# A change to a kernel

A Trainium2 kernel in Tile for eight cores. Each change is traced through the code before it is run; then its result is given, and at the end why.

## The inputs

From the reference program:

~~~python
kernel_name = 'mk_flamingo_gated_d1_seqx_r8_0db9f5'
~~~

The reference program's inputs, by name, type and shape, before any split over the cores:

~~~text
x: bfloat16 [32, 64, 512]
ctx_4096: bfloat16 [32, 64, 512]
g_xattn: bfloat16 [1]
g_ffn: bfloat16 [1]
L0_xattn_Wq: bfloat16 [512, 4096]
L0_xattn_Wk: bfloat16 [512, 512]
L0_xattn_Wv: bfloat16 [512, 512]
L0_xattn_Wo: bfloat16 [4096, 512]
L0_ffn_router_w: bfloat16 [512, 16]
L0_ffn_router_b: bfloat16 [16]
L0_ffn_router_bias: bfloat16 [16]
L0_ffn_ew1: bfloat16 [16, 512, 128]
L0_ffn_eb1: bfloat16 [16, 128]
L0_ffn_ew2: bfloat16 [16, 512, 128]
L0_ffn_eb2: bfloat16 [16, 128]
L0_ffn_ew3: bfloat16 [16, 128, 512]
L0_ffn_eb3: bfloat16 [16, 512]
L0_ffn_sw1: bfloat16 [512, 256]
L0_ffn_sb1: bfloat16 [256]
L0_ffn_sw2: bfloat16 [512, 256]
L0_ffn_sb2: bfloat16 [256]
L0_ffn_sw3: bfloat16 [256, 512]
L0_ffn_sb3: bfloat16 [512]
~~~

## The kernel

This version passes the check below.

~~~python
import math
from concourse import bass, mybir
from concourse.libnrt import (
    PhysicalAddress,
    get_dma_mask_from_physical,
    logical_to_physical_core_id,
)
from concourse.masks import make_identity
BF = mybir.dt.bfloat16
F32 = mybir.dt.float32
ALU = mybir.AluOpType
ACT = mybir.ActivationFunctionType
AX = mybir.AxisListType
D = 512
KT = 4
NB = 4
NG = 4
NH = 8
E = 16
EPS = 1e-5
SCALE = 1.0 / math.sqrt(128.0)
def input_shard_spec():
    ax = ("core_a", "core_b", "hbm")
    return {"x": (ax, None, None), "ctx_4096": (ax, None, None)}
def kernel(tc, ins, outs):
    nc = tc.nc
    ins = {n: v[tuple(slice(None) for _ in v.shape)] for n, v in ins.items()}
    x, ctx = ins["x"], ins["ctx_4096"]
    out = outs[0][:, :, :]
    xf = x.rearrange("(i b) s d -> i (b s) d", i=2)
    cf = ctx.rearrange("(i b) s d -> i (b s) d", i=2)
    outf = out.rearrange("(r i b) s d -> r i (b s) d", r=8, i=2)
    import contextlib
    with contextlib.ExitStack() as st:
        cp = st.enter_context(tc.sbuf_pool(name="const", bufs=1))
        wp = st.enter_context(tc.sbuf_pool(name="work", bufs=3))
        ps = st.enter_context(tc.psum_pool(name="ps", bufs=1))
        ms = st.enter_context(tc.manual_schedule(engines={
            mybir.EngineType.PE, mybir.EngineType.Activation, mybir.EngineType.DVE, mybir.EngineType.SP}))
        nc.scalar.preload_act_table_set("natural_log_exp_and_others")
        ident = cp.tile([128, 128], BF, name="ident")
        make_identity(nc, ident[:])
        eps = cp.tile([128, 1], F32, name="eps")
        nc.vector.memset(eps[:], EPS)
        x_sb = cp.tile([128, 2, D], BF, name="x_sb")
        c_sb = cp.tile([128, 2, D], BF, name="c_sb")
        nc.sync.dma_start(out=x_sb[:, 0, :], in_=xf[0])
        nc.scalar.dma_start(out=x_sb[:, 1, :], in_=xf[1])
        nc.sync.dma_start(out=c_sb[:, 0, :], in_=cf[0])
        nc.scalar.dma_start(out=c_sb[:, 1, :], in_=cf[1])
        wk = cp.tile([128, KT, D], BF, name="wk")
        wv = cp.tile([128, KT, D], BF, name="wv")
        wq_d = ins["L0_xattn_Wq"].rearrange("(p k) n -> p k n", k=KT)
        wo_d = ins["L0_xattn_Wo"].rearrange("(g h p) n -> g p h n", g=NG, p=128)
        wqp = [cp.tile([128, 2, KT, NH * 128], BF, name=f"wq{j}", tag=f"wq{j}") for j in range(2)]
        wq = [wqp[g // 2][:, g % 2] for g in range(NG)]
        wo = [cp.tile([128, NH, D], BF, name=f"wo{g}") for g in range(NG)]
        def load_q(g):
            nc.sync.dma_start(out=wq[g], in_=wq_d[:, :, g * 1024:(g + 1) * 1024])
        def load_o(g):
            nc.sync.dma_start(out=wo[g][:], in_=wo_d[g])
        nc.sync.dma_start(out=wk[:], in_=ins["L0_xattn_Wk"].rearrange("(p k) n -> p k n", k=KT))
        for z in range(2):
            nc.sync.dma_start(out=wq[0][:, :, z * 512:(z + 1) * 512], in_=wq_d[:, :, z * 512:(z + 1) * 512])
        nc.sync.dma_start(out=wv[:], in_=ins["L0_xattn_Wv"].rearrange("(p k) n -> p k n", k=KT))
        for g in range(1, NG):
            load_q(g)
        for g in range(NG):
            load_o(g)
        brow = cp.tile([36, 128], BF, name="brow")
        nc.gpsimd.dma_start(out=brow[0:16, :], in_=ins["L0_ffn_eb1"])
        nc.gpsimd.dma_start(out=brow[16:32, :], in_=ins["L0_ffn_eb2"])
        nc.gpsimd.dma_start(out=brow[32:34, :], in_=ins["L0_ffn_sb1"].rearrange("(a p) -> a p", p=128))
        nc.gpsimd.dma_start(out=brow[34:36, :], in_=ins["L0_ffn_sb2"].rearrange("(a p) -> a p", p=128))
        b3 = cp.tile([17, D], BF, name="b3")
        nc.gpsimd.dma_start(out=b3[0:16, :], in_=ins["L0_ffn_eb3"])
        nc.gpsimd.dma_start(out=b3[16:17, :], in_=ins["L0_ffn_sb3"].unsqueeze(0))
        rw = cp.tile([128, KT, E], BF, name="rw")
        nc.gpsimd.dma_start(out=rw[:], in_=ins["L0_ffn_router_w"].rearrange("(p k) n -> p k n", k=KT))
        rbb = cp.tile([128, 2, E], BF, name="rbb")
        nc.gpsimd.dma_start(out=rbb[:, 0, :], in_=ins["L0_ffn_router_b"].partition_broadcast(128))
        nc.gpsimd.dma_start(out=rbb[:, 1, :], in_=ins["L0_ffn_router_bias"].partition_broadcast(128))
        gg = cp.tile([128, 2], BF, name="gg")
        nc.gpsimd.dma_start(out=gg[:, 0:1], in_=ins["g_xattn"].partition_broadcast(128))
        nc.gpsimd.dma_start(out=gg[:, 1:2], in_=ins["g_ffn"].partition_broadcast(128))
        sw1 = cp.tile([128, KT, 256], BF, name="sw1")
        sw2 = cp.tile([128, KT, 256], BF, name="sw2")
        sw3 = cp.tile([128, 2, D], BF, name="sw3")
        nc.sync.dma_start(out=sw1[:], in_=ins["L0_ffn_sw1"].rearrange("(p k) n -> p k n", k=KT))
        nc.sync.dma_start(out=sw2[:], in_=ins["L0_ffn_sw2"].rearrange("(p k) n -> p k n", k=KT))
        nc.sync.dma_start(out=sw3[:], in_=ins["L0_ffn_sw3"].rearrange("(a p) n -> p a n", p=128))
        ew1, ew2, ew3 = [], [], []
        for q in range(4):
            a = cp.tile([128, 4, KT, 128], BF, name=f"ew1_{q}")
            b = cp.tile([128, 4, KT, 128], BF, name=f"ew2_{q}")
            c = cp.tile([128, 4, D], BF, name=f"ew3_{q}")
            es = slice(4 * q, 4 * q + 4)
            nc.sync.dma_start(out=a[:], in_=ins["L0_ffn_ew1"][es].rearrange("e (p k) n -> p e k n", k=KT))
            nc.sync.dma_start(out=b[:], in_=ins["L0_ffn_ew2"][es].rearrange("e (p k) n -> p e k n", k=KT))
            nc.sync.dma_start(out=c[:], in_=ins["L0_ffn_ew3"][es].rearrange("e p n -> p e n"))
            ew1.append(a); ew2.append(b); ew3.append(c)
        def ln_stats(srcs, tag):
            n = len(srcs)
            mv = wp.tile([128, n, 2], F32, name=f"mv{tag}")
            for i, s in enumerate(srcs):
                stt = wp.tile([128, 6], F32, name=f"bst{tag}{i}", tag="bst")
                nc.vector.bn_stats(out=stt[:], in_=s)
                nc.vector.bn_aggr(out=mv[:, i, :], in_=stt[:])
            return mv
        def ln_rstd(mv, n, tag):
            rs = wp.tile([128, n], F32, name=f"rs{tag}")
            nc.scalar.activation(rs[:], mv[:, :, 1], ACT.Ln, bias=eps[:])
            nc.scalar.activation(rs[:], rs[:], ACT.Exp, scale=-0.5)
            return rs
        def ln_apply(src, dst, mv, rs, i):
            nc.vector.tensor_scalar(out=dst, in0=src, scalar1=mv[:, i, 0:1], scalar2=rs[:, i:i + 1], op0=ALU.subtract, op1=ALU.mult)
        hsT = cp.tile([128, KT, NB, 128], BF, name="hsT")
        def transpose_rows(src):
            pt = ps.tile([128, KT, 128], BF, name="pt", tag="T", bufs=2)
            sv = src.rearrange("p (c k) -> p k c", k=KT)
            for k in range(KT):
                nc.tensor.transpose(pt[:, k, :], sv[:, k, :], ident[:])
            return pt
        mvx = ln_stats([x_sb[:, i, :] for i in range(2)], "a")
        for i in range(2):
            pt = transpose_rows(c_sb[:, i, :])
            nc.scalar.copy(hsT[:, :, 2 * i:2 * i + 2, 0:64], pt[:].rearrange("p k (b s) -> p k b s", b=2))
        rsx = ln_rstd(mvx, 2, "a")
        xns = []
        for i in range(2):
            xn = wp.tile([128, D], BF, name=f"xn{i}", tag="xn", bufs=2)
            ln_apply(x_sb[:, i, :], xn[:], mvx, rsx, i)
            xns.append(xn)
        for i in range(2):
            pt = transpose_rows(xns[i][:])
            (nc.vector.tensor_copy if i == 0 else nc.scalar.copy)(
                hsT[:, :, 2 * i:2 * i + 2, 64:128], pt[:].rearrange("p k (b s) -> p k b s", b=2))
        kT = cp.tile([128, NG, NB, 128], BF, name="kT")
        vv = cp.tile([128, NB, D], BF, name="vv")
        qT = [cp.tile([128, NB, NH, 64], BF, name=f"qT{g}") for g in range(NG)]
        oT = cp.tile([128, NG, NH, 256], BF, name="oT")
        def k_proj(g):
            pk = ps.tile([128, D], F32, name="pk", tag="Q", bufs=2)
            for k in range(KT):
                nc.tensor.matmul(pk[:], wk[:, k, g * 128:(g + 1) * 128], hsT[:, k].rearrange("p b s -> p (b s)"), start=k == 0, stop=k == KT - 1)
            nc.vector.tensor_scalar_mul(kT[:, g].rearrange("p b s -> p (b s)"), pk[:], SCALE)
        def v_proj(b):
            pk = ps.tile([128, D], F32, name="pk", tag="Q", bufs=2)
            for k in range(KT):
                nc.tensor.matmul(pk[:], hsT[:, k, b, :], wv[:, k, :], start=k == 0, stop=k == KT - 1)
            nc.vector.tensor_copy(vv[:, b, :], pk[:])
        def q_proj(g, hp, on_dve=False, t=None):
            bs = slice(0, NB) if t is None else slice(2 * t, 2 * t + 2)
            nb = bs.stop - bs.start
            pq = ps.tile([128, 2, nb, 64], F32, name="pq", tag="Q", bufs=2)
            for hh in range(2):
                h = 2 * hp + hh
                for k in range(KT):
                    nc.tensor.matmul(pq[:, hh], wq[g][:, k, h * 128:(h + 1) * 128], hsT[:, k, bs, 64:128], start=k == 0, stop=k == KT - 1)
            dst = qT[g][:, bs, 2 * hp:2 * hp + 2, :].rearrange("p b h s -> p h b s")
            (nc.vector.tensor_copy if on_dve else nc.scalar.copy)(dst, pq[:])
        po = [ps.tile([128, D], F32, name=f"po{i}", tag="P", bufs=2) for i in range(2)]
        def o_proj(g, t, half):
            for h in range(4 * half, 4 * half + 4):
                nc.tensor.matmul(po[t][:], oT[:, g, h, t * 128:(t + 1) * 128], wo[g][:, h, :], start=g == 0 and h == 0, stop=g == 3 and h == 7)
        def s_stage(g, b):
            s_ps = ps.tile([128, 4, 128], F32, name="s_ps", tag="S", bufs=2)
            for j in range(4):
                nc.tensor.matmul(s_ps[:, j, :], qT[g][:, b, 2 * j:2 * j + 2, :].rearrange("p h s -> p (h s)"), kT[:, g, b, :], start=True, stop=True)
            nm = wp.tile([128, 4], F32, name="nm", tag="nm")
            nc.vector.tensor_reduce(out=nm[:], in_=s_ps[:], axis=AX.X, op=ALU.max, negate=True)
            p_sb = wp.tile([128, 4, 128], BF, name="p_sb", tag="p_sb")
            sm = wp.tile([128, 4], F32, name="sm", tag="sm")
            for j in range(4):
                nc.scalar.activation(p_sb[:, j, :], s_ps[:, j, :], ACT.Exp, bias=nm[:, j:j + 1], scale=1.0, accum_out=sm[:, j:j + 1])
            return p_sb, sm
        def norm_stage(p_sb, sm):
            ri = wp.tile([128, 4], F32, name="ri", tag="ri")
            nc.vector.reciprocal(ri[:], sm[:])
            pn = wp.tile([128, 4, 128], BF, name="pn", tag="pn", bufs=3)
            nc.gpsimd.tensor_mul(pn[:], p_sb[:], ri[:].unsqueeze(2).to_broadcast([128, 4, 128]))
            return pn
        def t_stage(pn):
            t_ps = ps.tile([128, 4, 128], BF, name="t_ps", tag="T", bufs=2)
            for j in range(4):
                nc.tensor.transpose(t_ps[:, j, :], pn[:, j, :], ident[:])
            pT = wp.tile([128, 4, 128], BF, name="pT", tag="pT", bufs=2)
            nc.vector.tensor_copy(pT[:], t_ps[:])
            return pT
        def av_stage(g, b, pT):
            o_ps = ps.tile([128, NH, 64], F32, name="o_ps", tag="T", bufs=2)
            nc.tensor.matmul(o_ps[:].rearrange("p h s -> p (h s)"), vv[:, b, g * 128:(g + 1) * 128], pT[:].rearrange("p j c -> p (j c)"), start=True, stop=True)
            nc.vector.tensor_copy(oT[:, g, :, b * 64:(b + 1) * 64], o_ps[:])
        x1 = cp.tile([128, 2, D], F32, name="x1")
        xT = cp.tile([128, 2, KT, 128], BF, name="xT")
        gT = cp.tile([17, 2, 128], BF, name="gT")
        tg = cp.tile([128, 2], F32, name="tg")
        nc.scalar.activation(tg[:], gg[:], ACT.Exp, scale=2.0)
        nc.vector.tensor_scalar_add(tg[:], tg[:], 1.0)
        nc.vector.reciprocal(tg[:], tg[:])
        nc.vector.tensor_scalar(out=tg[:], in0=tg[:], scalar1=-2.0, scalar2=1.0, op0=ALU.mult, op1=ALU.add)
        tie_i = cp.tile([128, E], mybir.dt.int32, name="tie_i")
        nc.gpsimd.iota(tie_i[:], pattern=[[1, E]], base=0, channel_multiplier=0)
        rbias = cp.tile([128, E], F32, name="rbias")
        nc.vector.tensor_copy(rbias[:], tie_i[:])
        nc.vector.scalar_tensor_tensor(out=rbias[:], in0=rbias[:], scalar=-5e-7, in1=rbb[:, 1, :], op0=ALU.mult, op1=ALU.add)
        g8 = cp.tile([128, 2, 8], F32, name="g8")
        nc.vector.memset(g8[:], -1e30)
        gate = cp.tile([128, 2, E + 1], BF, name="gate")
        nc.vector.memset(gate[:], 1.0)
        def chain(t):
            nc.vector.scalar_tensor_tensor(out=x1[:, t, :], in0=po[t][:], scalar=tg[:, 0:1], in1=x_sb[:, t, :], op0=ALU.mult, op1=ALU.add)
            yield
            mv = ln_stats([x1[:, t, :]], f"b{t}")
            rs = ln_rstd(mv, 1, f"b{t}")
            yield
            xn = wp.tile([128, D], BF, name=f"xm{t}", tag="xn", bufs=2)
            ln_apply(x1[:, t, :], xn[:], mv, rs, 0)
            yield
            pt = transpose_rows(xn[:])
            nc.vector.tensor_copy(xT[:, t], pt[:])
            yield
            lg_ps = ps.tile([128, E], F32, name="lg_ps", tag="T", bufs=2)
            for k in range(KT):
                nc.tensor.matmul(lg_ps[:], xT[:, t, k, :], rw[:, k, :], start=k == 0, stop=k == KT - 1)
            lg = wp.tile([128, E], F32, name="lg", tag="lg")
            nc.vector.tensor_add(lg[:], lg_ps[:], rbb[:, 0, :])
            yield
            nlm = wp.tile([128, 1], F32, name="nlm", tag="nlm")
            nc.vector.tensor_reduce(out=nlm[:], in_=lg[:], axis=AX.X, op=ALU.max, negate=True)
            pe_ = wp.tile([128, E], F32, name="pe_", tag="pe_")
            pse = wp.tile([128, 1], F32, name="pse", tag="pse")
            nc.scalar.activation(pe_[:], lg[:], ACT.Exp, bias=nlm[:], scale=1.0, accum_out=pse[:])
            yield
            pri = wp.tile([128, 1], F32, name="pri", tag="pri")
            nc.vector.reciprocal(pri[:], pse[:])
            yield
            sc = wp.tile([128, E], F32, name="sc", tag="sc")
            nc.vector.scalar_tensor_tensor(out=sc[:], in0=pe_[:], scalar=pri[:], in1=rbias[:], op0=ALU.mult, op1=ALU.add)
            yield
            nc.vector.tensor_reduce(out=g8[:, t, 0:4], in_=sc[:].rearrange("p (a b) -> p a b", b=4), axis=AX.X, op=ALU.max)
            yield
            gs8 = wp.tile([128, 8], F32, name="gs8", tag="gs8")
            nc.vector.max(out=gs8[:], in_=g8[:, t, :])
            yield
            msk = wp.tile([128, 4], F32, name="msk", tag="msk")
            nc.vector.tensor_scalar(out=msk[:], in0=g8[:, t, 0:4], scalar1=gs8[:, 1:2], scalar2=1.0, op0=ALU.is_ge, op1=ALU.subtract)
            yield
            mg = wp.tile([128, E], F32, name="mg", tag="mg")
            nc.vector.scalar_tensor_tensor(
                out=mg[:].rearrange("p (a b) -> p a b", b=4),
                in0=msk[:].unsqueeze(2).to_broadcast([128, 4, 4]), scalar=1e30,
                in1=sc[:].rearrange("p (a b) -> p a b", b=4), op0=ALU.mult, op1=ALU.add)
            yield
            ms8 = wp.tile([128, 8], F32, name="ms8", tag="ms8")
            nc.vector.max(out=ms8[:], in_=mg[:])
            yield
            nc.vector.scalar_tensor_tensor(out=gate[:, t, 0:E], in0=mg[:], scalar=ms8[:, 1:2], in1=sc[:], op0=ALU.is_ge, op1=ALU.mult)
            yield
            gate_T(t)
            yield
        def gate_T(t):
            gT_ps = ps.tile([17, 128], BF, name="gT_ps", tag="T", bufs=2)
            nc.tensor.transpose(gT_ps[:], gate[:, t, :], ident[:])
            nc.vector.tensor_copy(gT[:, t, :], gT_ps[:])
        bT = cp.tile([128, 36], F32, name="bT")
        nh = [0]
        def hidden(t, w1, w2, b1, b2):
            nh[0] += 1
            hp = ps.tile([128, 2, 128], F32, name="hp", tag="QT"[nh[0] // 2 % 2], bufs=2)
            for j, w in enumerate((w1, w2)):
                for k in range(KT):
                    nc.tensor.matmul(hp[:, j, :], w(k), xT[:, t, k, :], start=k == 0, stop=k == KT - 1)
            sl = wp.tile([128, 128], BF, name="sl", tag="sl")
            nc.scalar.activation(sl[:], hp[:, 0, :], ACT.Silu, bias=b1)
            hh = wp.tile([128, 128], BF, name="hh", tag="hh", bufs=4)
            nc.vector.scalar_tensor_tensor(out=hh[:], in0=hp[:, 1, :], scalar=b2, in1=sl[:], op0=ALU.add, op1=ALU.mult)
            return hh
        def shared_hidden(t, a):
            cs = slice(a * 128, a * 128 + 128)
            return hidden(t, lambda k: sw1[:, k, cs], lambda k: sw2[:, k, cs], bT[:, 32 + a:33 + a], bT[:, 34 + a:35 + a])
        def expert_hidden(t, e):
            q, r = divmod(e, 4)
            return hidden(t, lambda k: ew1[q][:, r, k, :], lambda k: ew2[q][:, r, k, :], bT[:, e:e + 1], bT[:, 16 + e:17 + e])
        y = [None, None]
        def down(t, h, w3, first=False):
            nc.tensor.matmul(y[t][:], h, w3, start=first, stop=False)
        def gate_bc(t, q):
            gp = ps.tile([128, 4, 128], F32, name="gp", tag="S", bufs=2)
            for z in range(4):
                e = 4 * q + z
                nc.tensor.matmul(gp[:, z, :], gate[:, t, e:e + 1].to_broadcast([128, 128]), ident[:], start=True, stop=True)
            return gp
        res = [cp.tile([128, D], BF, name=f"res{t}") for t in range(2)]
        rv = [cp.tile([128, 8, D], BF, name=f"rv{t}", tag=f"wq{t}") for t in range(2)]
        ccs = []
        def moe(t, sh, side=iter(())):
            y[t] = ps.tile([128, D], F32, name=f"y{t}", tag="P", bufs=2)
            pend = [(h[:], sw3[:, a, :]) for a, h in enumerate(sh)]
            nd = 0
            for e in range(E):
                q, r = divmod(e, 4)
                if r == 0:
                    gp = gate_bc(t, q)
                hh = expert_hidden(t, e)
                hg = wp.tile([128, 128], BF, name="hg", tag="hg", bufs=4)
                nc.vector.tensor_mul(hg[:], hh[:], gp[:, r, :])
                pend.append((hg[:], ew3[q][:, r, :]))
                if len(pend) > 2:
                    down(t, *pend.pop(0), first=nd == 0)
                    nd += 1
                for _ in range(2):
                    next(side, None)
            for p in pend:
                down(t, *p)
            nc.tensor.matmul(y[t][:], gT[:, t, :], b3[:], start=False, stop=True)
            nc.vector.scalar_tensor_tensor(out=res[t][:], in0=y[t][:], scalar=tg[:, 1:2], in1=x1[:, t, :], op0=ALU.mult, op1=ALU.add)
            nc.sync.dma_start(out=outf[0, t], in_=res[t][:])
            if t == 0:
                ccs.append(st.enter_context(tc.collective(
                    replica_groups=[list(range(8))], shared_outs=[r[:] for r in rv], sems=2)))
            cc = ccs[0]
            for arm in tc.SwitchCoreId([mybir.EngineType.Pool, mybir.EngineType.SP]):
                rank = arm.logical % 8
                if rank == 0:
                    if t == 0:
                        cc.wait_entry_barrier(synchronizes=[r[:] for r in rv])
                    cc.wait_inc(cc.sems[t], 7 * 8, acquire=[rv[t][:]])
                    nc.sync.dma_start(out=outf[1:8, t].rearrange("r p d -> p r d"), in_=rv[t][:, 1:8, :])
                else:
                    src = arm.pa.phys
                    dst = logical_to_physical_core_id(arm.logical - rank, arm.node_id_4, trn_type="TRN2")
                    mask = get_dma_mask_from_physical(src, dst)
                    pa = PhysicalAddress.from_phys(dst)
                    es = [e for e in range(16) if mask >> e & 1][:8]
                    m = sum(1 << e for e in es)
                    cc.remote_dma(rv[t][:, rank, :], res[t][:], remote_sem=cc.sems[t], pid=pa.pnc, routing_id=pa.rid, dma_engine_mask=m)
        def O(g, t):
            return [lambda h=h: o_proj(g, t, h) for h in range(2)]
        def Q(g, ps_, t=None):
            return [lambda p=p: q_proj(g, p, t=t) for p in ps_]
        def V(*bs):
            return [lambda b=b: v_proj(b) for b in bs]
        units = [(g, 2 * t + b) for t in range(2) for g in range(NG) for b in range(2)]
        fills = [
            V(0) + Q(1, (0, 1)), V(1) + Q(1, (2, 3)),
            Q(2, (0, 1)), Q(2, (2, 3)),
            Q(3, (0, 1), 0) + O(0, 0)[:1], Q(3, (2, 3), 0) + O(0, 0)[1:],
            O(1, 0), V(2, 3),
            O(2, 0), Q(3, (0,), 1),
            O(3, 0), Q(3, (1, 2), 1),
            O(0, 1)[:1], Q(3, (3,), 1) + O(0, 1)[1:],
            O(1, 1)[:1], O(1, 1)[1:],
        ]
        for g in range(NG):
            k_proj(g)
        for hp in range(4):
            q_proj(0, hp, hp % 2 == 1)
        pns = {}
        side = chain(0)
        for u, (g, b) in enumerate(units):
            fill = fills[u]
            def pump(n):
                if u >= 11:
                    for _ in range(n):
                        next(side, None)
            sp = s_stage(g, b)
            pump(1)
            half = len(fill) // 2
            for f in fill[:half]:
                f()
            if u >= 2:
                pT = t_stage(pns[u - 2])
            pump(1)
            for f in fill[half:]:
                f()
            pump(1)
            if u >= 2:
                av_stage(*units[u - 2], pT)
            pns[u] = norm_stage(*sp)
            pump(1)
        w2, w3 = O(2, 1), O(3, 1)
        for z, u in enumerate((14, 15)):
            pT = t_stage(pns[u])
            w2[z]()
            av_stage(*units[u], pT)
        bT_ps = ps.tile([128, 36], BF, name="bT_ps", tag="T", bufs=2)
        nc.tensor.transpose(bT_ps[:], brow[:], ident[0:36, 0:36])
        nc.vector.tensor_copy(bT[:], bT_ps[:])
        for _ in side:
            pass
        for f in w3:
            f()
        side = chain(1)
        next(side)
        next(side)
        sh0 = [shared_hidden(0, a) for a in range(2)]
        moe(0, sh0, side)
        for _ in side:
            pass
        sh1 = [shared_hidden(1, a) for a in range(2)]
        moe(1, sh1)
~~~

## The check

Each version is built for the chip and then run in the instruction-level simulator with its race detector on. The run must end, and the outputs must be finite and agree with the reference within bounds. A version can fail by a data race, a semaphore race, a deadlock, NaN or inf, wrong values, a read of memory that it has not written, or a refusal by the build. The simulator fills memory that was never written with NaN and refuses most reads of bytes that still belong to an earlier tile. Tile gives a tile its slot at its first write; tiles of one tag take their slots in the order in which the code first writes them, while other ready work may be reordered; a deadlock over slots is found when the kernel is built.

## Change 1, to the kernel above

~~~diff
--- before.py
+++ after.py
@@ -36,12 +36,17 @@
         wp = st.enter_context(tc.sbuf_pool(name="work", bufs=3))
         ps = st.enter_context(tc.psum_pool(name="ps", bufs=1))
         ms = st.enter_context(tc.manual_schedule(engines={
-            mybir.EngineType.PE, mybir.EngineType.Activation, mybir.EngineType.DVE, mybir.EngineType.SP}))
+            mybir.EngineType.PE, mybir.EngineType.Activation, mybir.EngineType.DVE, mybir.EngineType.SP, mybir.EngineType.Pool}))
         nc.scalar.preload_act_table_set("natural_log_exp_and_others")
         ident = cp.tile([128, 128], BF, name="ident")
         make_identity(nc, ident[:])
         eps = cp.tile([128, 1], F32, name="eps")
         nc.vector.memset(eps[:], EPS)
+        warm = cp.tile([128, D], BF, name="warm")
+        nc.vector.memset(warm[:], 0.0)
+        wps = ps.tile([128, D], F32, name="wps", tag="S", bufs=2)
+        for _ in range(11):
+            nc.tensor.matmul(wps[:], warm[:, 0:128], warm[:], start=True, stop=True)
         x_sb = cp.tile([128, 2, D], BF, name="x_sb")
         c_sb = cp.tile([128, 2, D], BF, name="c_sb")
         nc.sync.dma_start(out=x_sb[:, 0, :], in_=xf[0])
@@ -122,10 +127,13 @@
                 nc.tensor.transpose(pt[:, k, :], sv[:, k, :], ident[:])
             return pt
         mvx = ln_stats([x_sb[:, i, :] for i in range(2)], "a")
+        rsx = None
         for i in range(2):
             pt = transpose_rows(c_sb[:, i, :])
-            nc.scalar.copy(hsT[:, :, 2 * i:2 * i + 2, 0:64], pt[:].rearrange("p k (b s) -> p k b s", b=2))
-        rsx = ln_rstd(mvx, 2, "a")
+            (nc.scalar.copy if i == 0 else nc.vector.tensor_copy)(
+                hsT[:, :, 2 * i:2 * i + 2, 0:64], pt[:].rearrange("p k (b s) -> p k b s", b=2))
+            if i == 0:
+                rsx = ln_rstd(mvx, 2, "a")
         xns = []
         for i in range(2):
             xn = wp.tile([128, D], BF, name=f"xn{i}", tag="xn", bufs=2)
@@ -187,27 +195,28 @@
             pT = wp.tile([128, 4, 128], BF, name="pT", tag="pT", bufs=2)
             nc.vector.tensor_copy(pT[:], t_ps[:])
             return pT
-        def av_stage(g, b, pT):
+        def av_stage(g, b, pT, on_act=False):
             o_ps = ps.tile([128, NH, 64], F32, name="o_ps", tag="T", bufs=2)
             nc.tensor.matmul(o_ps[:].rearrange("p h s -> p (h s)"), vv[:, b, g * 128:(g + 1) * 128], pT[:].rearrange("p j c -> p (j c)"), start=True, stop=True)
-            nc.vector.tensor_copy(oT[:, g, :, b * 64:(b + 1) * 64], o_ps[:])
+            (nc.scalar.copy if on_act else nc.vector.tensor_copy)(oT[:, g, :, b * 64:(b + 1) * 64], o_ps[:])
         x1 = cp.tile([128, 2, D], F32, name="x1")
         xT = cp.tile([128, 2, KT, 128], BF, name="xT")
         gT = cp.tile([17, 2, 128], BF, name="gT")
         tg = cp.tile([128, 2], F32, name="tg")
-        nc.scalar.activation(tg[:], gg[:], ACT.Exp, scale=2.0)
-        nc.vector.tensor_scalar_add(tg[:], tg[:], 1.0)
-        nc.vector.reciprocal(tg[:], tg[:])
-        nc.vector.tensor_scalar(out=tg[:], in0=tg[:], scalar1=-2.0, scalar2=1.0, op0=ALU.mult, op1=ALU.add)
         tie_i = cp.tile([128, E], mybir.dt.int32, name="tie_i")
-        nc.gpsimd.iota(tie_i[:], pattern=[[1, E]], base=0, channel_multiplier=0)
         rbias = cp.tile([128, E], F32, name="rbias")
-        nc.vector.tensor_copy(rbias[:], tie_i[:])
-        nc.vector.scalar_tensor_tensor(out=rbias[:], in0=rbias[:], scalar=-5e-7, in1=rbb[:, 1, :], op0=ALU.mult, op1=ALU.add)
         g8 = cp.tile([128, 2, 8], F32, name="g8")
-        nc.vector.memset(g8[:], -1e30)
         gate = cp.tile([128, 2, E + 1], BF, name="gate")
-        nc.vector.memset(gate[:], 1.0)
+        def gates():
+            nc.scalar.activation(tg[:], gg[:], ACT.Exp, scale=2.0)
+            nc.vector.tensor_scalar_add(tg[:], tg[:], 1.0)
+            nc.vector.reciprocal(tg[:], tg[:])
+            nc.vector.tensor_scalar(out=tg[:], in0=tg[:], scalar1=-2.0, scalar2=1.0, op0=ALU.mult, op1=ALU.add)
+            nc.gpsimd.iota(tie_i[:], pattern=[[1, E]], base=0, channel_multiplier=0)
+            nc.vector.tensor_copy(rbias[:], tie_i[:])
+            nc.vector.scalar_tensor_tensor(out=rbias[:], in0=rbias[:], scalar=-5e-7, in1=rbb[:, 1, :], op0=ALU.mult, op1=ALU.add)
+            nc.vector.memset(g8[:], -1e30)
+            nc.vector.memset(gate[:], 1.0)
         def chain(t):
             nc.vector.scalar_tensor_tensor(out=x1[:, t, :], in0=po[t][:], scalar=tg[:, 0:1], in1=x_sb[:, t, :], op0=ALU.mult, op1=ALU.add)
             yield
@@ -256,8 +265,6 @@
             nc.vector.max(out=ms8[:], in_=mg[:])
             yield
             nc.vector.scalar_tensor_tensor(out=gate[:, t, 0:E], in0=mg[:], scalar=ms8[:, 1:2], in1=sc[:], op0=ALU.is_ge, op1=ALU.mult)
-            yield
-            gate_T(t)
             yield
         def gate_T(t):
             gT_ps = ps.tile([17, 128], BF, name="gT_ps", tag="T", bufs=2)
@@ -273,7 +280,7 @@
                     nc.tensor.matmul(hp[:, j, :], w(k), xT[:, t, k, :], start=k == 0, stop=k == KT - 1)
             sl = wp.tile([128, 128], BF, name="sl", tag="sl")
             nc.scalar.activation(sl[:], hp[:, 0, :], ACT.Silu, bias=b1)
-            hh = wp.tile([128, 128], BF, name="hh", tag="hh", bufs=4)
+            hh = wp.tile([128, 128], BF, name="hh", tag="hh", bufs=6)
             nc.vector.scalar_tensor_tensor(out=hh[:], in0=hp[:, 1, :], scalar=b2, in1=sl[:], op0=ALU.add, op1=ALU.mult)
             return hh
         def shared_hidden(t, a):
@@ -294,25 +301,41 @@
         res = [cp.tile([128, D], BF, name=f"res{t}") for t in range(2)]
         rv = [cp.tile([128, 8, D], BF, name=f"rv{t}", tag=f"wq{t}") for t in range(2)]
         ccs = []
-        def moe(t, sh, side=iter(())):
+        def moe(t, items, acts):
             y[t] = ps.tile([128, D], F32, name=f"y{t}", tag="P", bufs=2)
-            pend = [(h[:], sw3[:, a, :]) for a, h in enumerate(sh)]
+            pend = []
+            gps = {}
             nd = 0
-            for e in range(E):
-                q, r = divmod(e, 4)
-                if r == 0:
-                    gp = gate_bc(t, q)
-                hh = expert_hidden(t, e)
-                hg = wp.tile([128, 128], BF, name="hg", tag="hg", bufs=4)
-                nc.vector.tensor_mul(hg[:], hh[:], gp[:, r, :])
-                pend.append((hg[:], ew3[q][:, r, :]))
-                if len(pend) > 2:
-                    down(t, *pend.pop(0), first=nd == 0)
+            def flush():
+                nonlocal nd
+                h, w3, gi = pend.pop(0)
+                if gi is not None:
+                    q, r = divmod(gi, 4)
+                    if q not in gps:
+                        gps[q] = gate_bc(t, q)
+                    hg = wp.tile([128, 128], BF, name="hg", tag="hg", bufs=4)
+                    nc.vector.tensor_mul(hg[:], h, gps[q][:, r, :])
+                    h = hg[:]
+                late.append((h, w3))
+                while len(late) > 1:
+                    down(t, *late.pop(0), first=nd == 0)
                     nd += 1
-                for _ in range(2):
-                    next(side, None)
-            for p in pend:
-                down(t, *p)
+            late = []
+            for n, (kind, i) in enumerate(items):
+                if kind == "s":
+                    pend.append((shared_hidden(t, i)[:], sw3[:, i, :], None))
+                else:
+                    q, r = divmod(i, 4)
+                    pend.append((expert_hidden(t, i)[:], ew3[q][:, r, :], i))
+                acts(n)
+                while len(pend) > (LAG if n >= LAG else 9):
+                    flush()
+            while pend:
+                flush()
+            gate_T(t)
+            yield
+            while late:
+                down(t, *late.pop(0))
             nc.tensor.matmul(y[t][:], gT[:, t, :], b3[:], start=False, stop=True)
             nc.vector.scalar_tensor_tensor(out=res[t][:], in0=y[t][:], scalar=tg[:, 1:2], in1=x1[:, t, :], op0=ALU.mult, op1=ALU.add)
             nc.sync.dma_start(out=outf[0, t], in_=res[t][:])
@@ -335,6 +358,7 @@
                     es = [e for e in range(16) if mask >> e & 1][:8]
                     m = sum(1 << e for e in es)
                     cc.remote_dma(rv[t][:, rank, :], res[t][:], remote_sem=cc.sems[t], pid=pa.pnc, routing_id=pa.rid, dma_engine_mask=m)
+            yield
         def O(g, t):
             return [lambda h=h: o_proj(g, t, h) for h in range(2)]
         def Q(g, ps_, t=None):
@@ -343,60 +367,72 @@
             return [lambda b=b: v_proj(b) for b in bs]
         units = [(g, 2 * t + b) for t in range(2) for g in range(NG) for b in range(2)]
         fills = [
-            V(0) + Q(1, (0, 1)), V(1) + Q(1, (2, 3)),
-            Q(2, (0, 1)), Q(2, (2, 3)),
-            Q(3, (0, 1), 0) + O(0, 0)[:1], Q(3, (2, 3), 0) + O(0, 0)[1:],
-            O(1, 0), V(2, 3),
-            O(2, 0), Q(3, (0,), 1),
-            O(3, 0), Q(3, (1, 2), 1),
-            O(0, 1)[:1], Q(3, (3,), 1) + O(0, 1)[1:],
-            O(1, 1)[:1], O(1, 1)[1:],
+            (Q(1, (1, 2)), V(0)), (Q(1, (3,)), Q(2, (0,)) + V(1)),
+            (Q(2, (1,)), Q(2, (2,))), (Q(2, (3,)), Q(3, (0, 1), 0)),
+            (Q(3, (2, 3), 0), O(0, 0)[:1]), ([], O(0, 0)[1:] + O(1, 0)[:1]),
+            (V(2), O(1, 0)[1:]), (V(3), Q(3, (0,), 1)),
+            ([], O(2, 0)), (Q(3, (1,), 1), Q(3, (2,), 1)),
+            ([], O(3, 0)), (Q(3, (3,), 1), []),
+            ([], O(0, 1)[:1]), ([], O(0, 1)[1:]),
+            ([], O(1, 1)[:1]), ([], O(1, 1)[1:]),
         ]
         for g in range(NG):
             k_proj(g)
         for hp in range(4):
             q_proj(0, hp, hp % 2 == 1)
+        q_proj(1, 0)
         pns = {}
         side = chain(0)
         for u, (g, b) in enumerate(units):
-            fill = fills[u]
+            pre, post = fills[u]
             def pump(n):
                 if u >= 11:
                     for _ in range(n):
                         next(side, None)
             sp = s_stage(g, b)
-            pump(1)
-            half = len(fill) // 2
-            for f in fill[:half]:
+            for f in pre:
                 f()
             if u >= 2:
                 pT = t_stage(pns[u - 2])
-            pump(1)
-            for f in fill[half:]:
+            pump(2)
+            for f in post:
                 f()
-            pump(1)
             if u >= 2:
-                av_stage(*units[u - 2], pT)
+                av_stage(*units[u - 2], pT, on_act=u >= 8)
             pns[u] = norm_stage(*sp)
-            pump(1)
+            pump(2)
+            if u == 8:
+                gates()
+                bT_ps = ps.tile([128, 36], BF, name="bT_ps", tag="T", bufs=2)
+                nc.tensor.transpose(bT_ps[:], brow[:], ident[0:36, 0:36])
+                nc.vector.tensor_copy(bT[:], bT_ps[:])
         w2, w3 = O(2, 1), O(3, 1)
         for z, u in enumerate((14, 15)):
             pT = t_stage(pns[u])
             w2[z]()
             av_stage(*units[u], pT)
-        bT_ps = ps.tile([128, 36], BF, name="bT_ps", tag="T", bufs=2)
-        nc.tensor.transpose(bT_ps[:], brow[:], ident[0:36, 0:36])
-        nc.vector.tensor_copy(bT[:], bT_ps[:])
         for _ in side:
             pass
-        for f in w3:
-            f()
-        side = chain(1)
-        next(side)
-        next(side)
-        sh0 = [shared_hidden(0, a) for a in range(2)]
-        moe(0, sh0, side)
-        for _ in side:
+        side1 = chain(1)
+        def acts0(n):
+            if n in (2, 3):
+                w3[n - 2]()
+            if n == 3:
+                next(side1)
+            if 4 <= n <= 8:
+                next(side1)
+            if n > 8:
+                next(side1, None)
+                next(side1, None)
+        LAG = 4
+        items = [("s", 0), ("s", 1)] + [("e", e) for e in range(E)]
+        m0 = moe(0, items, acts0)
+        next(m0)
+        items1 = [("e", e) for e in range(E)] + [("s", 0), ("s", 1)]
+        def acts1(n):
+            if n == 2:
+                for _ in m0:
+                    pass
+        LAG = 2
+        for _ in moe(1, items1, acts1):
             pass
-        sh1 = [shared_hidden(1, a) for a in range(2)]
-        moe(1, sh1)
~~~

### Trace

1. The diff, hunk by hunk.
 - `manual_schedule` gains `EngineType.Pool`, so the Pool queue follows program order.
 - New SBUF tile `warm`, and `wps` in PSUM tag "S", written by 11 matmuls.
 - The second context evacuation moves to DVE, and `ln_rstd` moves between the two.
 - `av_stage` gets `on_act`, which picks ScalarE for the `o_ps` to `oT` copy.
 - The setup of `tg`, `tie_i`, `rbias`, `g8` and `gate` goes into `gates()`, called at u == 8.
 - `gate_T` leaves `chain`; tag "hh" goes from 4 to 6 bufs.
 - `moe` becomes a generator with `pend`, `late`, `gps` and `LAG`.
 - `fills` becomes (pre, post) pairs; the unit loop, the place of `bT_ps` and the tail are rewritten.

2. Warm-up. `nc.vector.memset(warm[:], 0.0)` writes all 512 columns before the matmuls read `warm[:, 0:128]` and `warm[:]`. `wps` is 512 fp32, which is 2 KiB or one bank. Tags T, Q, P and S at 2 bufs each hold eight banks, as many as the Trainium skill gives PSUM per partition. `wps` has no reader, so its slot frees after its matmuls, and `s_ps` can take it. Closed.

3. SBUF space. The large const tiles sum to about 190,050 bytes per partition, with `warm` at 1,024. The work pool is about 15,900 with small tags padded: xn 2,048, p_sb 3,072, pn 3,072, pT 2,048, sl 768, hh 6 × 256 = 1,536, hg 1,024, and about 2,300 of small ones. The sum is near 205,950, against about 208 KiB usable. It fits by roughly 7,000 bytes.

4. Evacuations. ScalarE and VectorE may both read PSUM, so the `nc.vector.tensor_copy` of `pt` and the `nc.scalar.copy` of `o_ps` are legal. `mvx` is computed before the loop, so `ln_rstd(mvx, 2, "a")` inside it reads written bytes. Closed by `mvx = ln_stats(...)`.

5. `gates()`. The first reader of `tg` is `chain(0)`, pumped only when `u >= 11`. The call stands at the end of u = 8, so `tg`, `rbias`, `g8` and `gate` are written first. `bT` is written there too, and `hidden` reads it only in `moe`. `tie_i` is written by `iota` on Pool just before the DVE copy. Closed.

6. `fills`, the q side. Units are 0:(0,0), 1:(0,1), 2:(1,0), 3:(1,1), 4:(2,0), 5:(2,1), 6:(3,0), 7:(3,1), 8:(0,2), 9:(0,3), 10:(1,2), 11:(1,3), 12:(2,2), 13:(2,3), 14:(3,2), 15:(3,3). `s_stage` for g = 1 comes at u = 2: pair 0 is made before the loop, pairs 1 and 2 at u = 0, pair 3 at u = 1. For g = 2 at u = 4, the pairs come at u = 1, 2, 2, 3. For g = 3, t = 0 at u = 6, they come at u = 3, 3, 4, 4. For g = 3, t = 1 at u = 14, they come at u = 7, 9, 9, 11. All precede their reads.

7. `fills`, the v side. `av_stage(*units[u - 2], pT)` at u = 2 needs `vv` of b = 0, made in post of u = 0. At u = 3 it needs b = 1, made at u = 1. At u = 10 and 11 it needs b = 2 and 3, made at u = 6 and 7. Closed.

8. `fills`, the o side. `o_proj(g, t, half)` reads `oT[:, g, h, t * 128:(t + 1) * 128]`, which is the 64 columns of b = 2t and the 64 of b = 2t + 1. Both units of (g, t) must have passed `av_stage`. The loop runs `s_stage`, pre, `t_stage(pns[u - 2])`, post, then `av_stage(*units[u - 2], ...)`. Anything in post of trip u therefore sees units up to u - 3 only.
 - u = 4, post `O(0, 0)[:1]`: needs units 0 and 1, written at u = 2 and 3. Good.
 - u = 5, post `O(0, 0)[1:] + O(1, 0)[:1]`: the second part needs units 2 and 3. Unit 2 was done at the end of u = 4. Unit 3 = (1,1) is done by `av_stage` at the end of u = 5, after post.

9. Does anything else write `oT[:, 1, 0:4, 64:128]` before that? The only writer of `oT` is the copy in `av_stage`, into `oT[:, g, :, b * 64:(b + 1) * 64]`. For g = 1, b = 1 it is called once, at u = 5 after the post fills. `oT` is a const tile with its own tag and no memset, so these bytes have never been written. The PE runs in program order under `manual_schedule`, and a dependency tracker orders a read only after writes already traced. The later copy becomes a write after this read. So `o_proj(1, 0, 0)` loads as its stationary operand four [128, 128] blocks, each with 64 unwritten columns.

10. Consequence. Under the check, never-written SBUF is NaN. Those columns become output rows 64 to 127 of `po[0]`, which would carry NaN through `x1`. The passing kernel placed `O(1, 0)` in trip 6, after unit 3 was stored.

11. Remaining o fills. `O(1, 0)[1:]` at u = 6 needs unit 3, stored at u = 5. `O(2, 0)` at u = 8 needs unit 5, stored at u = 7. `O(3, 0)` at u = 10 needs unit 7, stored at u = 9. `O(0, 1)` at u = 12 needs unit 9, stored at u = 11. `O(1, 1)` at u = 14 needs unit 11, stored at u = 13. In the tail, `w2` needs unit 13, stored at u = 15. Only the one at u = 5 is early.

12. `moe` slots. With LAG = 4, at n = 5 the live hh tiles are s0 in `late`, then s1, e0, e1, e2 and the new e3: six, equal to bufs. At n = 6 they are s1 and e0 to e4, six again; afterwards five. The hg tiles number at most two. `gp` of quarter q + 1 needs the slot of q - 1, whose last multiply is earlier in order. No cycle over slots.

13. `chain(1)` and the P tag. `w3` ends at n = 3, just before the first `next(side1)`, which reads `po[1]`; the 14 yields are used up by n = 12. `y[0]` takes the slot of `po[0]` after `chain(0)`, and `y[1]` that of `po[1]`. `moe(0)` resumes at n = 2 of `moe(1)`, before any flush there, with one entry left in `late`. `gT` is written by `gate_T(t)` before the yield. Closed.

14. Weighing. One fault is certain on every schedule: at u = 5 a matmul reads columns of `oT` that its `av_stage` writes only later. The forecast is a failure by a read of never-written memory, with NaN in the output (E) as the other name under which the same fault could be reported.

Verdict before the run: it reads memory that it has not written, or goes out of bounds (chance of passing: 3 in 100).

### Result

The version read memory that it had not written, or went out of bounds.

~~~text
concourse.bass_interp.WorkerFailure: Worker process crashed during simulation: 1 (exit code 1), 2 (exit code 1), 3 (exit code 1), 4 (exit code 1), 5 (exit code 1), 6 (exit code 1), 7 (exit code 1), 8 (exit code 1)
Worker 1 raised RuntimeError: Attempt to read data for sbuf tensor oT_243 (id: 52) accessed memory that's partially uninitialized
(The other workers' errors are in this exception's `raised`, and on stderr.)
~~~

## Trying a fix

Steps 8 and 9 found it: worker 1's `oT_243`, "partially uninitialized", is `oT` read by `O(1, 0)[:1]` in post of u = 5, before `av_stage` stores unit 3. That half must move to u = 6, where `O(1, 0)[1:]` already stands.

~~~diff
--- before.py
+++ after.py
@@ -370,6 +370,6 @@
             (Q(1, (1, 2)), V(0)), (Q(1, (3,)), Q(2, (0,)) + V(1)),
             (Q(2, (1,)), Q(2, (2,))), (Q(2, (3,)), Q(3, (0, 1), 0)),
-            (Q(3, (2, 3), 0), O(0, 0)[:1]), ([], O(0, 0)[1:] + O(1, 0)[:1]),
-            (V(2), O(1, 0)[1:]), (V(3), Q(3, (0,), 1)),
+            (Q(3, (2, 3), 0), O(0, 0)[:1]), ([], O(0, 0)[1:]),
+            (V(2), O(1, 0)), (V(3), Q(3, (0,), 1)),
             ([], O(2, 0)), (Q(3, (1,), 1), Q(3, (2,), 1)),
             ([], O(3, 0)), (Q(3, (3,), 1), []),
~~~

With both halves of `O(1, 0)` in post of u = 6, unit 3's copy at the end of u = 5 precedes them in program order, so every column read is written. `po[0]` still starts at u = 4 and stops at u = 10, before `chain(0)`. No tile or byte is added. The remaining risk is a fault hidden later, in the six hh slots or in the resumed `moe(0)` with its collective; the counts there close. Chance of passing: 90 in 100.

The patched version passed the check.

The run confirms that the read of `oT` is closed and that no later fault shows in the check; it was not run on a chip. The patch cures the fault and adds no order beyond the true dependency. It gives up one o-half as filler at u = 5. "must move to u = 6" is too strong: pre or post of u = 7 also follows the store and comes before the half that ends the sum in `po[0]` at u = 10.

## Why change 1 failed

The rule comes from the order of the loop body: post fills run before `av_stage(*units[u - 2], ...)`, so in trip u they see units up to u - 3. Dependencies follow the written order, so a later copy cannot feed an earlier matmul. In the starting kernel `O(1, 0)` stood in trip 6.

A chip would be harmed: the product would use whatever those bytes held, giving wrong rows 64 to 127 of `po[0]` (not run).

The trace in hindsight. The forecast was right. Steps 8 and 9 decided it, and both hold. The result settles which name the fault takes: the simulator refused the read of `oT`, so the NaN path of step 10 was not reached. The failing run stopped at the read, but the patched version keeps the `LAG` slots, the move of `gates()` and the `y` tiles of steps 5, 12 and 13, and passed with them.

To carry over. When fill work is moved to an earlier place in a hand-pipelined loop, or a store that it reads to a later one, list for each fill the trip and the place within it at which the last unit it reads is stored; a half-filled tile, with one of two batches present, is the case to look for.
